# A change to a kernel

A Trainium2 kernel in raw Bass. Each change is traced through the code before it is run; then its result is given, and at the end why.

## The inputs

From the reference program:

~~~python
kernel_name = 'mk_flamingo_gated_d2_seqx_r4_70f2af'
~~~

The reference program's inputs, by name, type and shape:

~~~text
x: float32 [4, 512, 256]
ctx_1024: float32 [4, 64, 256]
mask_1x1xSxS2_ik0: int32 [1, 1, 512, 64]
g_xattn: float32 [2]
g_ffn: float32 [2]
L0_xattn_Wq: float32 [256, 256]
L0_xattn_Wk: float32 [256, 256]
L0_xattn_Wv: float32 [256, 256]
L0_xattn_Wo: float32 [256, 256]
L0_ffn_Wr: float32 [256, 8]
L0_ffn_br: float32 [8]
L0_ffn_W1: float32 [8, 256, 1024]
L0_ffn_b1: float32 [8, 1024]
L0_ffn_W2: float32 [8, 1024, 512]
L0_ffn_b2: float32 [8, 512]
L0_ffn_W3: float32 [8, 512, 256]
L0_ffn_b3: float32 [8, 256]
L1_xattn_Wq_w: float32 [256, 256]
L1_xattn_Wq_b: float32 [256]
L1_xattn_Wk_w: float32 [256, 256]
L1_xattn_Wk_b: float32 [256]
L1_xattn_Wv_w: float32 [256, 256]
L1_xattn_Wv_b: float32 [256]
L1_xattn_Wo_w: float32 [256, 256]
L1_xattn_Wo_b: float32 [256]
L1_ffn_gate_w: float32 [2, 256]
L1_ffn_w1: float32 [2, 256, 1024]
L1_ffn_b1: float32 [2, 1024]
L1_ffn_w2: float32 [2, 1024, 256]
L1_ffn_b2: float32 [2, 256]
L1_ffn_sw1: float32 [256, 1024]
L1_ffn_sb1: float32 [1024]
L1_ffn_sw2: float32 [1024, 256]
L1_ffn_sb2: float32 [256]
~~~

## The kernel

This version passes the check below. Parts that the changes do not touch are left out, as marked.

~~~python
import numpy as np
from contextlib import ExitStack
import concourse.bass as bass
from concourse import mybir
F32 = mybir.dt.float32
F32R = mybir.dt.float32r
BF16 = mybir.dt.bfloat16
I32 = mybir.dt.int32
ALU = mybir.AluOpType
ACT = mybir.ActivationFunctionType
AX = mybir.AxisListType
B, S, D = 4, 512, 256
# ... lines 13 to 16 left out
T = B * S
NT = T // P
TB = S // P
# ... lines 20 to 25 left out
SLOT = 256
# ... lines 27 to 37 left out
def mm3(nc, out, wh, wl, xh, xl, start, stop):
    nc.tensor.matmul(out, wh, xh, start=start, stop=False)
    nc.tensor.matmul(out, wh, xl, start=False, stop=False)
    return nc.tensor.matmul(out, wl, xh, start=False, stop=stop)
def layernorm_stats(nc, link, x_tiles, st, mv, var, half, tmp, rstd, shift):
    n = len(x_tiles)
    for i, x in enumerate(x_tiles):
        last = nc.vector.bn_stats(st[:, i, :], x)
    link(last)
    for i in range(n):
        last = nc.vector.bn_aggr(mv[:, i, :], st[:, i, :])
    link(last)
    link(nc.vector.tensor_scalar(var, mv[:, :, 1], EPS, None, ALU.add))
    nc.vector.tensor_scalar(half, mv[:, :, 1], EPS, -0.5, ALU.add, ALU.mult)
    link(nc.vector.tensor_scalar(rstd.bitcast(I32), var.bitcast(I32), 1, None, ALU.logical_shift_right))
    link(nc.vector.tensor_scalar(rstd.bitcast(I32), rstd.bitcast(I32), -1.0, float(RSQRT_SEED), ALU.mult, ALU.add))
    for _ in range(3):
        link(nc.vector.tensor_tensor(tmp, rstd, rstd, ALU.mult))
        link(nc.vector.tensor_tensor(tmp, tmp, half, ALU.mult))
        link(nc.vector.scalar_tensor_tensor(out=rstd, in0=tmp, scalar=1.5, in1=rstd, op0=ALU.add, op1=ALU.mult))
    return nc.vector.scalar_tensor_tensor(out=shift, in0=mv[:, :, 0], scalar=-1.0, in1=rstd, op0=ALU.mult, op1=ALU.mult)
def attention_phase(nc, k, L, io):
    soft = L == 1
    E = E1 if soft else E0
    ctx = ExitStack()
    with ctx:
        def sb(name, shape, dt=F32):
            return ctx.enter_context(nc.sbuf_tensor(f"{name}_{L}", shape, dt))
        def sem(name):
            return ctx.enter_context(nc.semaphore(f"{name}_{L}"))
# ... lines 68 to 79 left out
        qT_hi = sb("qT_hi", [P, 2, C, S], F32R)
        qT_lo = sb("qT_lo", [P, 2, C, S], F32R)
        oT_hi = sb("oT_hi", [P, C, S], F32R)
        oT_lo = sb("oT_lo", [P, C, S], F32R)
        rw = sb("rw", [P, C, E])
        xrT = sb("xrT", [P, C, S]) if not soft else None
        ctx_hi, ctx_lo = (sb(n, [P, C, B, 2, KEYS], F32R) for n in ("ctx_hi", "ctx_lo"))
        if soft:
# ... lines 88 to 91 left out
            bo_hi = sb("bo_hi", [P, D], F32R)
            bo_lo = sb("bo_lo", [P, D], F32R)
            ones_r = sb("ones_r", [P, P], F32R)
# ... lines 95 to 100 left out
            pT = sb("pT", [P, PAIRS, S])
            ctx_raw = sb("ctx_raw", [P, C, B, KEYS])
            den, rden = sb("den", [P, 2, HEADS]), sb("rden", [P, 2, HEADS])
            yg = w_raw[:, 0:2].rearrange("p w c d -> p (w c) d")
        else:
            ctx_raw = sb("ctx_raw", [P, C, B, KEYS])
            br = sb("br", [P, E])
            prob = sb("prob", [P, 3, S])
# ... lines 109 to 113 left out
        n1_ok, t1_done, th1_ok, tl1_ok = (sem(n) for n in ("n1_ok", "t1_done", "th1_ok", "tl1_ok"))
        n2_ok, t2_done, th2_ok, st1_ok, st2_ok = (sem(n) for n in ("n2_ok", "t2_done", "th2_ok", "st1_ok", "st2_ok"))
        q_done, qh_ok, ql_ok = sem("q_done"), sem("qh_ok"), sem("ql_ok")
        s_done, p_ok, pv_done, ol_ok = (sem(n) for n in ("s_done", "p_ok", "pv_done", "ol_ok"))
        y_done, y_used, lg_done, lg_ok = (sem(n) for n in ("y_done", "y_used", "lg_done", "lg_ok"))
        if soft:
            cl_ok, mx_ok, sub_ok, sum_ok, nm_ok, pt_done, pc_ok, oh_ok, rw_ok, tl2_ok, yg_ok = (
                sem(n) for n in ("cl_ok", "mx_ok", "sub_ok", "sum_ok", "nm_ok", "pt_done", "pc_ok", "oh_ok", "rw_ok", "tl2_ok", "yg_ok"))
        else:
            x_ld = [sem(f"x_ld{b}") for b in range(B - 1)]
            x_ld.append(x_ld[-1])
            i_ok, mk_ok, tg_ok, g_ld, z_ok, z_st = (sem(n) for n in ("i_ok", "mk_ok", "tg_ok", "g_ld", "z_ok", "z_st"))
# ... lines 126 to 132 stand in the diff
            if not soft:
                sp.dma_start(k["x"][:, 0:TB, :], io["x"][0]).then_inc(x_ld[0], 16)
                sp.dma_start(ctx_raw[:], io["ctx"]).then_inc(ctx_ld, 16)
                sp.dma_start(w_raw[:], io["wa"][L]).then_inc(w_ld, 16)
                for b in range(1, B):
# ... lines 138 to 140 left out
                sp.dma_start(rw[:], io["rw"][L]).then_inc(c_ld, 16)
# ... lines 142 to 152 left out
            else:
                sp.dma_start(ctx_raw[:], io["ctx"]).then_inc(ctx_ld, 16)
                sp.dma_start(w_raw[:], io["wa"][L]).then_inc(w_ld, 16)
# ... lines 156 to 159 left out
                sp.dma_start(rw[:], io["rw"][L]).then_inc(c_ld, 16)
        @block.gpsimd
        def _(pool):
            if soft:
                def gather(b):
                    if b:
                        pool.wait_ge(st1_ok, b)
                    for i in range(TB):
                        t = b * TB + i
                        pool.indirect_dma_start(out=yg[:, i, :], out_offset=None, in_=k["ys0"],
                                                in_offset=bass.IndirectOffsetOnAxis(ap=k["pos0"][:, t:t + 1], axis=0)).then_inc(yg_ok, 16)
# ... lines 171 to 185 stand in the diff
                                                rden[:, (n - 1) % 2, :, None].to_broadcast([P, HEADS, KEYS]), ALU.mult).then_inc(nm_ok, 1)
            else:
                nc.gpsimd.memset(k["ident"][:], 0.0).then_inc(i_ok, 1)
                nc.gpsimd.memset(k["head_rows"][:], 1.0).then_inc(i_ok, 1)
                nc.gpsimd.memset(k["below"][:], 1.0).then_inc(i_ok, 1)
# ... lines 191 to 204 left out
        def _(act):
            act.wait_ge(ctx_ld, 16)
            nc.scalar.activation(ctx_hi[:], ctx_raw[:, :, :, None, :].to_broadcast([P, C, B, 2, KEYS]), ACT.Copy).then_inc(ctxh_ok, 1)
            act.wait_ge(w_ld, 16)
            for w in range(4):
                nc.scalar.activation(w_hi[:, w], w_raw[:, w], ACT.Copy).then_inc(wh_ok, 1)
            if not soft:
# ... lines 212 to 217 left out
            if soft:
# ... lines 219 to 221 left out
            else:
                last = nc.scalar.activation(kT[:], ps[:, 4:6, 0:B * KEYS], ACT.Copy)
            last.then_inc(kT_ok, 1)
            act.wait_ge(kT_ok, 1)
            if not soft:
                act.wait_ge(mk_ok, 3)
            def spread(c):
                for h in range(HPC):
                    nc.scalar.activation(kz_hi[:, :, c, h * KEYS:(h + 1) * KEYS],
                                         kT[:, c, :].rearrange("p (b n) -> p b n", b=B), ACT.Copy,
                                         scale=k["head_rows"][:, h:h + 1]).then_inc(kzh_ok, 1)
            def input_hi(b):
                act.wait_ge(t1_done, b + 1)
                nc.scalar.activation(k["xT_hi"][:, :, b * S:(b + 1) * S], ps[:, 0:2, :], ACT.Copy).then_inc(th1_ok, 1)
            def q_hi(b):
                act.wait_ge(q_done, b + 1)
                if b >= 2:
                    act.wait_ge(s_done, (TB if soft else PAIRS) * (b - 1))
                if soft:
                    for m in range(C):
                        last = nc.scalar.activation(qT_hi[:, b % 2, m], ps[:, 2 + m, :], ACT.Identity, bias=bq[:, m:m + 1])
                else:
                    last = nc.scalar.activation(qT_hi[:, b % 2], ps[:, 2:4, :], ACT.Copy)
                last.then_inc(qh_ok, 1)
            def norm_1(b):
                act.wait_ge(st1_ok, b + 1)
                if b:
                    act.wait_ge(t1_done, b)
                for i in range(TB):
                    last = nc.scalar.activation(xq[:, i, :], k["x"][:, b * TB + i, :], ACT.Identity,
                                                bias=ln_shift[:, 0, i:i + 1], scale=ln_rstd[:, 0, i:i + 1])
                last.then_inc(n1_ok, 1)
            def norm_2(b):
                act.wait_ge(st2_ok, b + 1)
                for i in range(TB):
                    last = nc.scalar.activation(k["xn"][:, b * TB + i, :], k["x"][:, b * TB + i, :], ACT.Identity,
                                                bias=ln_shift[:, 1, i:i + 1], scale=ln_rstd[:, 1, i:i + 1])
                last.then_inc(n2_ok, 1)
            spread(0)
            if soft:
                norm_1(0)
            input_hi(0)
# ... lines 264 to 269 stand in the diff
                def attend(b, pairs):
                    for j in pairs:
                        n = b * PAIRS + j
                        act.wait_ge(s_done, n + 1)
                        if n >= 3:
                            act.wait_ge(pv_done, n - 2)
                        nc.scalar.activation(prob[:, n % 3, :], ps[:, 4 + n % 2, :], ACT.Sigmoid, scale=SCALE).then_inc(p_ok, 1)
                for s in range(B + 1):
                    if s + 1 < B:
                        input_hi(s + 1)
                    if s < B:
                        attend(s, range(0, PAIRS // 2))
                    if s >= 1:
                        norm_2(s - 1)
                    if s + 1 < B:
                        q_hi(s + 1)
                    if s < B:
                        attend(s, range(PAIRS // 2, PAIRS))
                    if s + 2 < B:
                        norm_1(s + 2)
                    if s >= 1:
                        act.wait_ge(t2_done, s)
                        if s > 1:
                            act.wait_ge(lg_done, s - 1)
                        nc.scalar.activation(xrT[:], ps[:, 0:2, :], ACT.Copy).then_inc(th2_ok, 1)
            else:
                for n in range(TICKS):
                    b, r = divmod(n, TB)
                    if 1 <= n < NT + 1:
                        act.wait_ge(sub_ok, n)
                        nc.scalar.activation(sc[:, (n - 1) % 3], sc[:, (n - 1) % 3], ACT.Exp, scale=SCALE).then_inc(p_ok, 1)
                    if 2 <= n < NT + 2:
                        act.wait_ge(pt_done, n - 1)
                        if (n - 2) % TB == 0 and n > 2:
                            act.wait_ge(pv_done, (n - 2) // TB)
# ... lines 305 to 326 stand in the diff
            def link(ins):
                chain[0] += 1
                ins.then_inc(dve_chain, 1)
                dve.wait_ge(dve_chain, chain[0])
            def statistics(b, kind, done, used):
                if b:
                    dve.wait_ge(used, b)
                layernorm_stats(nc, link, [k["x"][:, t, :] for t in range(b * TB, (b + 1) * TB)], ln_st, ln_mv, ln_var[:],
                                ln_half[:], ln_tmp[:], ln_rstd[:, kind], ln_shift[:, kind]).then_inc(done, 1)
                dve.wait_ge(done, b + 1)
# ... lines 337 to 347 stand in the diff
            def norm_2(b):
                statistics(b, 1, st2_ok, n2_ok)
            def input_lo(b, th, tl):
                dve.wait_ge(th, b + 1)
                nc.vector.tensor_tensor(k["xT_lo"][:, :, b * S:(b + 1) * S], ps[:, 0:2, :],
                                        f32(k["xT_hi"][:, :, b * S:(b + 1) * S]), ALU.subtract).then_inc(tl, 1)
            def q_lo(b):
                dve.wait_ge(qh_ok, b + 1)
                if soft:
                    for m in range(C):
                        last = nc.vector.scalar_tensor_tensor(out=qT_lo[:, b % 2, m], in0=ps[:, 2 + m, :], scalar=bq[:, m:m + 1],
                                                              in1=f32(qT_hi[:, b % 2, m]), op0=ALU.add, op1=ALU.subtract)
                else:
                    last = nc.vector.tensor_tensor(qT_lo[:, b % 2], ps[:, 2:4, :], f32(qT_hi[:, b % 2]), ALU.subtract)
                last.then_inc(ql_ok, 1)
            def output_parts(b, c):
                if b and c == 0:
                    dve.wait_ge(y_done, TB * b)
# ... lines 366 to 371 stand in the diff
                for i in range(TB):
                    n = b * TB + i
                    dve.wait_ge(y_done, n + 1)
                    nc.vector.scalar_tensor_tensor(out=k["x"][:, n, :], in0=ps[:, 2 + n % 2, 0:D], scalar=k["tg"][:, L:L + 1],
                                                   in1=k["x"][:, n, :], op0=ALU.mult, op1=ALU.add).then_inc(y_used, 1)
# ... lines 377 to 383 stand in the diff
                    last = nc.vector.tensor_tensor(k["lg0"][:, b * TB:(b + 1) * TB, :], lg, br[:, None, :].to_broadcast([P, TB, E]), ALU.add)
                last.then_inc(lg_ok, 1)
            def weights_lo(w):
                dve.wait_ge(wh_ok, w + 1)
                nc.vector.tensor_tensor(w_lo[:, w], w_raw[:, w], f32(w_hi[:, w]), ALU.subtract).then_inc(wl_ok, 1)
            def spread_lo(c):
                for h in range(HPC):
                    dve.wait_ge(kzh_ok, c * HPC + h + 1)
                    nc.vector.scalar_tensor_tensor(out=kz_lo[:, :, c, h * KEYS:(h + 1) * KEYS],
                                                   in0=kT[:, c, :].rearrange("p (b n) -> p b n", b=B), scalar=k["head_rows"][:, h:h + 1],
                                                   in1=f32(kz_hi[:, :, c, h * KEYS:(h + 1) * KEYS]),
                                                   op0=ALU.mult, op1=ALU.subtract).then_inc(kzl_ok, 1)
# ... lines 396 to 401 left out
            if not soft:
                norm_1(0)
            weights_lo(WQ)
            weights_lo(WO)
            if soft:
                norm_1(0)
            dve.wait_ge(c_ld, CLD)
            if soft:
                link(nc.vector.tensor_copy(rw_hi[:], rw[:]))
                link(nc.vector.tensor_copy(bo_hi[:], bo[:]))
                link(nc.vector.memset(cap[:, 0, :], 1.0))
                nc.vector.tensor_tensor(rw_lo[:], rw[:], f32(rw_hi[:]), ALU.subtract).then_inc(rw_ok, 1)
                nc.vector.tensor_tensor(bo_lo[:], bo[:], f32(bo_hi[:]), ALU.subtract).then_inc(rw_ok, 1)
                nc.vector.tensor_copy(ones_r[:].rearrange("p (a n) -> p a n", a=2), cap[:, 0:1, :].to_broadcast([P, 2, KEYS])).then_inc(rw_ok, 1)
                dve.wait_ge(rw_ok, 3)
                link(nc.vector.tensor_scalar(cap[:], mask_i[:], 0.0, HUGE - MASKED, ALU.not_equal, ALU.mult))
                link(nc.vector.tensor_scalar(cap[:], cap[:], MASKED, None, ALU.add))
            dve.wait_ge(vz0, 2 if soft else 1)
            for b in range(B):
                dve.wait_ge(vp_done, b + 1)
                src = ps[:, 6 + b % 2, 0:D].rearrange("p (j a d) -> p j a d", a=2, d=HD)
                for a in range(2):
                    r = slice(a * KEYS, (a + 1) * KEYS)
                    if soft:
                        last = nc.vector.tensor_tensor(vz[r, b, :, a * HD:(a + 1) * HD], src[r, :, a, :],
                                                       bv[r, :].rearrange("p (j a d) -> p j a d", a=2, d=HD)[:, :, a, :], ALU.add)
                    else:
                        last = nc.vector.tensor_copy(vz[r, b, :, a * HD:(a + 1) * HD], src[r, :, a, :])
                last.then_inc(vz_ok, 1)
            spread_lo(0)
            input_lo(0, th1_ok, tl1_ok)
# ... lines 433 to 438 stand in the diff
                        input_lo(s + 1, th1_ok, tl1_ok)
                    if s >= 1:
                        norm_2(s - 1)
                    if s < B:
                        output_parts(s, 0)
                    if s + 1 < B:
                        q_lo(s + 1)
                    if s + 2 < B:
                        norm_1(s + 2)
                    if s < B:
                        output_parts(s, 1)
                        residual(s)
                    if s >= 1:
                        logits(s - 1)
            else:
                for n in range(TICKS):
                    b, r = divmod(n, TB)
                    if n < NT:
# ... lines 457 to 465 left out
                        nc.vector.tensor_reduce(top[:, n % 2], sc[:, n % 3], AX.X, ALU.max).then_inc(mx_ok, 1)
                    if 1 <= n < NT + 1:
                        dve.wait_ge(p_ok, n)
                        if n >= 3:
# ... lines 470 to 493 stand in the diff
                pe.wait_ge(n1_ok, b + 1)
                if b:
                    pe.wait_ge(tl1_ok, b)
                if not soft and b >= 3:
                    pe.wait_ge(th2_ok, b - 2)
                for c in range(C):
                    for i in range(TB):
                        last = nc.tensor.transpose(ps[:, c, i * P:(i + 1) * P], xq[:, i, c * P:(c + 1) * P], k["ident"][:])
                last.then_inc(t1_done, 1)
            def q_proj(b):
                pe.wait_ge(tl1_ok, b + 1)
                pe.wait_ge(wl_ok, WQ + 1)
                if b:
                    pe.wait_ge(ql_ok, b)
                if not soft:
                    if b >= 2:
                        pe.wait_ge(y_used, TB * (b - 1))
# ... lines 511 to 517 stand in the diff
                        last = mm3(nc, ps[:, 2 + m, :], w_hi[:, WQ, c, w], w_lo[:, WQ, c, w],
                                   k["xT_hi"][:, c, b * S:(b + 1) * S], k["xT_lo"][:, c, b * S:(b + 1) * S], c == 0, c == C - 1)
                last.then_inc(q_done, 1)
            def project(b):
                pe.wait_ge(ol_ok, (1 if soft else C) * (b + 1))
# ... lines 523 to 538 stand in the diff
                    for i in range(TB):
                        last = nc.tensor.transpose(ps[:, c, i * P:(i + 1) * P], k["xn"][:, b * TB + i, c * P:(c + 1) * P], k["ident"][:])
                last.then_inc(t2_done, 1)
            def logits(b):
                pe.wait_ge(tl2_ok if soft else th2_ok, b + 1)
# ... lines 544 to 550 stand in the diff
                            last = nc.tensor.matmul(o, xrT[:, c, i * P:(i + 1) * P], rw[:, c, :], start=c == 0, stop=c == C - 1)
                last.then_inc(lg_done, 1)
            def attend(b, pairs):
                for j in pairs:
                    n = b * PAIRS + j
                    if j < PAIRS:
# ... lines 557 to 559 left out
                        mm3(nc, ps[:, 4 + n % 2, :], kz_hi[:, b, c, o:o + P], kz_lo[:, b, c, o:o + P],
                            qT_hi[:, b % 2, c], qT_lo[:, b % 2, c], True, True).then_inc(s_done, 1)
                    if j:
                        jj = j - 1
                        pe.wait_ge(p_ok, n)
                        if jj % 4 == 0 and b:
                            pe.wait_ge(ol_ok, C * (b - 1) + jj // 4 + 1)
                        r = 2 * HD * (jj % 4)
                        nc.tensor.matmul(ps[r:r + 2 * HD, 6 + jj // 4, :], vz[:, b, jj, :], prob[:, (n - 1) % 3, :],
                                         start=True, stop=True).then_inc(pv_done, 1)
            def scores(n):
                b, i = divmod(n, TB)
                if i == 0:
                    pe.wait_ge(ql_ok, b + 1)
                if n:
                    pe.wait_ge(cl_ok, n)
                t = slice(i * P, (i + 1) * P)
                for c in range(C):
                    last = mm3(nc, ps[:, 6 + c, :], qT_hi[:, b % 2, c, t], qT_lo[:, b % 2, c, t],
                               kz_hi[:, b, c, :], kz_lo[:, b, c, :], True, True)
                last.then_inc(s_done, 1)
# ... lines 581 to 583 left out
                    pe.wait_ge(pc_ok, n)
                for j in range(PAIRS):
                    last = nc.tensor.transpose(ps[:, 4 + j // 4, (j % 4) * P:(j % 4 + 1) * P],
                                               sc[:, n % 3, 2 * j:2 * j + 2, :].rearrange("p h n -> p (h n)"), k["ident"][:])
                last.then_inc(pt_done, 1)
# ... lines 589 to 597 stand in the diff
                last.then_inc(pv_done, 1)
            pe.wait_ge(wl_ok, WK + 1)
            pe.wait_ge(ctxl_ok, 1)
            for m in range(C):
                for c in range(C):
                    w = slice(m * P, (m + 1) * P)
                    last = mm3(nc, ps[:, 4 + m, 0:B * KEYS], w_hi[:, WK, c, w], w_lo[:, WK, c, w],
# ... lines 605 to 607 left out
            for b in range(B):
                if b >= 2:
                    pe.wait_ge(vz_ok, b - 1)
                if b == 2:
                    if not soft:
                        pe.wait_ge(i_ok, 5)
                        pe.wait_ge(mk_ok, 3)
                    input_T(0)
                for c in range(C):
                    last = mm3(nc, ps[:, 6 + b % 2, 0:D], ctx_hi[:, c, b].rearrange("p t n -> p (t n)"),
# ... lines 618 to 620 left out
            if soft:
# ... lines 622 to 626 left out
            if not soft:
                for s in range(B + 1):
                    if s + 1 < B:
                        input_T(s + 1)
                    if s == 0:
                        pe.wait_ge(ql_ok, 1)
                    if s < B:
                        pe.wait_ge(ql_ok, s + 1)
# ... lines 635 to 639 left out
                    if s >= 1:
                        pe.wait_ge(tl1_ok, min(s + 2, B))
                        if s >= 2:
                            pe.wait_ge(th2_ok, s - 1)
                        rows_T(s - 1)
                    if s < B:
                        pe.wait_ge(ql_ok, min(s + 2, B))
                        if s >= 2:
                            pe.wait_ge(lg_ok, s - 1)
                        project(s)
                    if s >= 1:
                        pe.wait_ge(y_used, TB * min(s + 1, B))
                        if s >= 2:
# ... lines 653 to 681 stand in the diff
        self.meta_ok, self.pos_ok = meta_ok, pos_ok
def routing_steps(nc, k, L, sb, sem):
    E = E1 if L else E0
    lg, pos, meta, xs = (k[f"{n}{L}"] for n in ("lg", "pos", "meta", "xs"))
    top = sb("top", [P, NT])
    eq = sb("eq", [P, NT, E])
    rank = sb("rank", [P, E])
    oh = sb("oh", [P, NT, E])
    oh_b = sb("oh_b", [P, NT, E], BF16)
    tot = sb("tot", [P, E, NT])
    inside = sb("inside", [P, E, NT])
    upto = sb("upto", [P, E, NT])
# ... lines 694 to 701 left out
    place = sb("place", [P, NT, E])
    posf = sb("posf", [P, NT])
    chain_s, consts, oh_ok, pre_ok, pos_ok, scat, meta_ok = (
        sem(n) for n in ("r_chain", "consts", "oh_ok", "pre_ok", "pos_ok", "scat", "meta_ok"))
    if L:
        exp_step = sem("exp_step")
    ps = k["ps"]
    def on_pool(pool):
# ... lines 710 to 721 left out
        for t in range(NT):
            pool.indirect_dma_start(out=xs, out_offset=bass.IndirectOffsetOnAxis(ap=pos[:, t:t + 1], axis=0),
                                    in_=k["xn"][:, t, :], in_offset=None).then_inc(scat, 16)
        pool.wait_ge(scat, 16 * NT)
    def on_act(act):
        if L:
            act.wait_ge(exp_step, 1)
            nc.scalar.activation(eq[:], eq[:], ACT.Exp).then_inc(exp_step, 1)
    def on_dve(dve, between=lambda step: None):
        chain = [0]
        def link(ins):
            chain[0] += 1
            ins.then_inc(chain_s, 1)
            dve.wait_ge(chain_s, chain[0])
        def first_best(src):
            link(nc.vector.tensor_reduce(top[:], src, AX.X, ALU.max))
            link(nc.vector.tensor_tensor(eq[:], src, top[:, :, None].to_broadcast([P, NT, E]), ALU.is_ge))
            link(nc.vector.tensor_tensor(eq[:], eq[:], rank[:, None, :].to_broadcast([P, NT, E]), ALU.mult))
            link(nc.vector.tensor_reduce(top[:], eq[:], AX.X, ALU.max))
            link(nc.vector.tensor_tensor(oh[:], eq[:], top[:, :, None].to_broadcast([P, NT, E]), ALU.is_ge))
        dve.wait_ge(consts, E + T // SLOT + 6)
        if L:
            link(nc.vector.tensor_reduce(top[:], lg[:], AX.X, ALU.max))
            nc.vector.tensor_tensor(eq[:], lg[:], top[:, :, None].to_broadcast([P, NT, E]), ALU.subtract).then_inc(exp_step, 1)
            dve.wait_ge(exp_step, 2)
            link(nc.vector.tensor_copy(lg[:], eq[:]))
        first_best(lg[:])
        nc.vector.tensor_copy(oh_b[:], oh[:]).then_inc(oh_ok, 1)
        between(0)
        dve.wait_ge(pre_ok, 1)
        link(nc.vector.tensor_copy(tot[:], ps[:, 1, 0:NT * E].rearrange("p (t e) -> p e t", e=E)))
        link(nc.vector.tensor_tensor_scan(upto[:].rearrange("p e t -> p (e t)"), inside[:].rearrange("p e t -> p (e t)"),
                                          tot[:].rearrange("p e t -> p (e t)"), 0.0, ALU.mult, ALU.add))
        link(nc.vector.tensor_tensor(over[:], upto[:, :, NT - 1:NT].to_broadcast([P, E, T // SLOT]),
                                     step[:, None, :].to_broadcast([P, E, T // SLOT]), ALU.is_gt))
        link(nc.vector.tensor_reduce(slots[:], over[:], AX.X, ALU.add))
        link(nc.vector.tensor_scalar(some[:], slots[:], 0.0, None, ALU.is_gt))
        link(nc.vector.tensor_tensor_scan(ends[:, 1:E + 1], ones[:], slots[:], 0.0, ALU.mult, ALU.add))
        link(nc.vector.tensor_tensor_scan(seen[:, 1:E + 1], ones[:], some[:], 0.0, ALU.mult, ALU.add))
        link(nc.vector.scalar_tensor_tensor(out=word[:], in0=ends[:, 1:E + 1], scalar=float(1 << BITS), in1=ends[:, 0:E],
                                            op0=ALU.mult, op1=ALU.add))
        link(nc.vector.scalar_tensor_tensor(out=word[:], in0=seen[:, 0:E], scalar=float(1 << 2 * BITS), in1=word[:],
                                            op0=ALU.mult, op1=ALU.add))
# ... lines 765 to 768 left out
        link(nc.vector.tensor_scalar(slots[:], ends[:, 0:E], float(SLOT), float(0 if L else SLOT), ALU.mult, ALU.add))
        link(nc.vector.tensor_tensor(tot[:], tot[:], slots[:, :, None].to_broadcast([P, E, NT]), ALU.add))
        link(nc.vector.tensor_tensor(place[:], ps[:, 0, 0:NT * E].rearrange("p (t e) -> p t e", e=E),
                                     tot[:].rearrange("p e t -> p t e"), ALU.add))
        link(nc.vector.tensor_tensor(place[:], place[:], oh[:], ALU.mult))
        link(nc.vector.tensor_reduce(posf[:], place[:], AX.X, ALU.add))
        nc.vector.tensor_copy(pos[:], posf[:]).then_inc(pos_ok, 1)
    def on_pe(pe):
        pe.wait_ge(oh_ok, 1)
        rows = oh_b[:].rearrange("p t e -> p (t e)")
        nc.tensor.matmul(ps[:, 0, 0:NT * E], k["below"][:], rows, start=True, stop=True)
        nc.tensor.matmul(ps[:, 1, 0:NT * E], k["ones_b"][:], rows, start=True, stop=True).then_inc(pre_ok, 1)
# ... lines 781 to 788 left out
def experts_phase(nc, k, io):
    BL = M1 + M2
    ctx = ExitStack()
    with ctx:
# ... lines 793 to 817 left out
        gelu_ok, hh_ok, hl_ok, y_done, y_used = (sem(n) for n in ("gelu_ok", "hh_ok", "hl_ok", "y_done", "y_used"))
        ps, meta, xs, ys = k["ps"], k["meta0"], k["xs0"], k["ys0"]
# ... lines 820 to 838 left out
        def _(pool):
            def rows_of(scratch, s):
                return scratch[bass.ds((s + 1) * SLOT, SLOT), :].rearrange("(t p) d -> p t d", p=P)
            def slot(s, e=None):
                pool.wait_ge(gt_done, s + 1)
                pool.dma_start(xg[:], rows_of(xs, s + 1)).then_inc(xg_ld, 16)
                pool.wait_ge(y_used, HALVES * s + HALVES)
# ... lines 846 to 865 left out
            pool.wait_ge(y_used, HALVES * n1 + HALVES)
# ... lines 867 to 869 left out
        def _(act):
            def slot(s, v=None):
                for m in range(BL):
# ... lines 873 to 875 left out
                    if v is not None and m in W2_AT:
# ... lines 877 to 879 left out
                        nc.scalar.activation(w2_hi[:, i], w2_raw[:, i], ACT.Copy).then_inc(w2h_ok, 1)
                    if v is not None and m == W3_AT:
                        act.wait_ge(w3_ld, 16 * v + 16)
                        act.wait_ge(y_done, (s + 1) * HALVES + 1)
                        nc.scalar.activation(w3_hi[:], w3_raw[:], ACT.Copy).then_inc(w3h_ok, 1)
                    if m == M1 - 1:
                        transposed(s + 1)
            def transposed(s):
                act.wait_ge(gt_done, s + 1)
                nc.scalar.activation(gT_hi[:], ps[:, 0, :].rearrange("p (c n) -> p c n", c=C), ACT.Copy).then_inc(gh_ok, 1)
# ... lines 890 to 892 left out
            with act.Fori(0, E0) as e:
                n0, n1, v = slots_of(nc, act, meta, e, SLOTS0)
                with act.If(n0 < n1):
# ... lines 896 to 898 left out
                    for h in range(W1Q):
                        w = slice(h * Q1, (h + 1) * Q1)
                        nc.scalar.activation(w1_hi[:, w], w1_raw[:, w], ACT.Copy).then_inc(w1h_ok, 1)
# ... lines 902 to 912 left out
        def _(dve):
# ... lines 914 to 917 left out
            def finish(s, loads):
                dve.wait_ge(b3_ld, 16 * loads)
                dve.wait_ge(y_st, 16 * s + 16)
                for t in range(HALVES):
                    dve.wait_ge(y_done, HALVES * s + t + 2)
                    nc.vector.tensor_tensor(yo[:, t], ps[:, 4 + t, 0:D], b3e[:], ALU.add).then_inc(y_used, 1)
# ... lines 924 to 966 left out
        def _(pe):
# ... lines 968 to 974 left out
            def slot(s, v=None):
                pe.wait_ge(gl_ok, s + 1)
                for m in range(M1):
# ... lines 978 to 980 left out
                    for c in range(C):
                        last = mm3(nc, ps[:, 2 + m % 2, 0:SLOT], w1_hi[:, m, c], w1_lo[:, m, c], gT_hi[:, c], gT_lo[:, c], c == 0, c == C - 1)
                    last.then_inc(hb_done, 1)
                transpose_slot(s + 1)
                for m in range(M2):
# ... lines 986 to 988 left out
                    for j in range(M1):
                        if m == 0:
                            pe.wait_ge(hl_ok, s * BL + j + 3)
                        last = mm3(nc, ps[:, 2 + m % 2, 0:SLOT], w2_hi[:, m, j], w2_lo[:, m, j], h_hi[:, j], h_lo[:, j], j == 0, j == M1 - 1)
# ... lines 993 to 995 left out
                pe.wait_ge(y_used, HALVES * s + 2)
                for j in range(M2):
                    pe.wait_ge(hl_ok, s * BL + M1 + j + 3)
                    for t in range(HALVES):
                        r = slice(t * P, (t + 1) * P)
                        last = mm3(nc, ps[:, 4 + t, 0:D], h_hi[:, M1 + j, r], h_lo[:, M1 + j, r], w3_hi[:, j], w3_lo[:, j], j == 0, j == M2 - 1)
                        if j == M2 - 1:
                            last.then_inc(y_done, 1)
            pe.sem_inc(hb_done, 1)
            pe.sem_inc(y_done, HALVES + 1)
# ... lines 1006 to 1018 left out
def last_ffn_phase(nc, k, io, out):
# ... lines 1020 to 1023 left out
    with ctx:
# ... lines 1025 to 1032 left out
        yg = k["xn"]
# ... lines 1034 to 1051 left out
        relu_ok, hh_ok, hl_ok, y_done, y_used = (sem(n) for n in ("relu_ok", "hh_ok", "hl_ok", "y_done", "y_used"))
        ps, meta, xs, ys = k["ps"], k["meta1"], k["xs1"], k["ys1"]
# ... lines 1054 to 1077 left out
        def _(pool):
            def slot(s):
                pool.wait_ge(gt_done, s + 1)
                pool.dma_start(xg, xs[bass.ds((s + 1) * SLOT, SLOT), :].rearrange("(t p) d -> p t d", p=P)).then_inc(xg_ld, 16)
                pool.wait_ge(y_used, HALVES * (s + PB) + HALVES + 2)
# ... lines 1083 to 1085 left out
            pool.dma_start(ys[SLOTS1 * SLOT:(SLOTS1 + 1) * SLOT, :].rearrange("(t p) d -> p t d", p=P), yg[:, 0:HALVES, :]).then_inc(y_st, 16)
# ... lines 1087 to 1096 left out
            nc.gpsimd.tensor_tensor(tick[:, 1:2], tick[:, 0:1], tick[:, 0:1], ALU.add).then_inc(tick_ok, 1)
            pool.wait_ge(tick_ok, 2)
            for t in range(NT):
                pool.indirect_dma_start(out=yg[:, t, :], out_offset=None, in_=ys,
                                        in_offset=bass.IndirectOffsetOnAxis(ap=k["pos1"][:, t:t + 1], axis=0)).then_inc(got, 16)
        @block.scalar
        def _(act):
            def weights_hi(n):
                act.wait_ge(w_ld[n % 2], 16 * (n // 2 + 1))
                nc.scalar.activation(parts(n)[0], raw[n % 2], ACT.Copy).then_inc(wh_ok, 1)
# ... lines 1107 to 1113 left out
            def transposed(s):
                act.wait_ge(gt_done, s + 1)
                nc.scalar.activation(gT_hi[:], ps[:, 0, :].rearrange("p (c n) -> p c n", c=C), ACT.Copy).then_inc(gh_ok, 1)
# ... lines 1117 to 1136 left out
        def _(dve):
            chain = [0]
            def link(ins):
                chain[0] += 1
                ins.then_inc(chain_s, 1)
                dve.wait_ge(chain_s, chain[0])
# ... lines 1143 to 1158 left out
            def add_shared(q, t, x_tile):
                dve.wait_ge(y_done, HALVES * q + t + 1)
                nc.vector.scalar_tensor_tensor(out=x_tile, in0=ps[:, 4 + t, 0:D], scalar=k["tg"][:, 3:4], in1=x_tile,
                                               op0=ALU.mult, op1=ALU.add).then_inc(y_used, 1)
            def add_routed(t):
                return nc.vector.scalar_tensor_tensor(out=k["x"][:, t, :], in0=yg[:, t, :], scalar=k["tg"][:, 3:4],
                                                      in1=k["x"][:, t, :], op0=ALU.mult, op1=ALU.add)
            dve.sem_inc(hl_ok, 2)
            dve.sem_inc(y_used, 2)
# ... lines 1168 to 1184 left out
            link(nc.vector.tensor_tensor(row[:, 0], b2[:, 0], b2[:, 1], ALU.add))
            link(nc.vector.tensor_tensor(row[:, 0], row[:, 0], b2[:, E1], ALU.add))
            link(nc.vector.tensor_copy(row[:, 1], row[:, 0]))
            dve.wait_ge(row_done, E1)
            for e in range(E1):
                link(nc.vector.tensor_tensor(row[:, e], row[:, e], ps[:, 7 - e, 0:D], ALU.add))
            for e in range(E1):
                n0, n1, _ = slots_of(nc, dve, meta, e, SLOTS1)
                with dve.If(n0 < n1):
                    with dve.Fori(n0, n1) as s:
# ... lines 1195 to 1197 left out
                        for t in range(HALVES):
                            dve.wait_ge(y_done, HALVES * (s + PB) + t + 1)
                            nc.vector.tensor_tensor(yo[:, t], ps[:, 4 + t, 0:D], row[:, e], ALU.add).then_inc(y_used, 1)
# ... lines 1201 to 1207 left out
            dve.wait_ge(y_used, (UNITS - PB + n1) * HALVES + 2)
            dve.wait_ge(got, 16 * NT)
# ... lines 1210 to 1216 left out
            dve.wait_ge(y_used, (UNITS + n1) * HALVES + 2)
            dve.sem_inc(x_ok, TB)
        @block.tensor
        def _(pe):
# ... lines 1221 to 1227 left out
            def unit(q, f, xh, xl, between=lambda: None, weights=None):
                if weights:
                    pe.wait_ge(wl_ok, weights[0])
                for m in range(MH):
                    pe.wait_ge(relu_ok, q * MH + m + 1)
                    w = slice(m * P, (m + 1) * P)
                    for c in range(C):
                        last = mm3(nc, ps[:, 2 + m % 2, 0:SLOT], w1_hi[:, f, c, w], w1_lo[:, f, c, w], xh(c), xl(c), c == 0, c == C - 1)
# ... lines 1236 to 1239 left out
                for t in range(HALVES):
                    pe.wait_ge(y_used, HALVES * q + t + 1)
                    r = slice(t * P, (t + 1) * P)
                    for j in range(MH):
                        if t == 0:
                            pe.wait_ge(hl_ok, q * MH + j + 3)
                        last = mm3(nc, ps[:, 4 + t, 0:D], h_hi[:, j, r], h_lo[:, j, r], w2_hi[:, f, j], w2_lo[:, f, j], j == 0, j == MH - 1)
                    last.then_inc(y_done, 1)
            def shared(q, u, weights=None):
                unit(q, E1, lambda c: k["xT_hi"][:, c, bass.ds(u * SLOT, SLOT)],
# ... lines 1250 to 1255 left out
            for e in range(E1):
                pe.wait_ge(wl_ok, EARLY + 2 * (e + 1))
                pe.wait_ge(rb_ok, e + 1)
                for j in range(MH):
                    last = mm3(nc, ps[:, 6 + e, 0:D], rb_hi[:, j], rb_lo[:, j], w2_hi[:, e, j], w2_lo[:, e, j], j == 0, j == MH - 1)
# ... lines 1261 to 1272 left out
def build(nc, io, out):
    ctx = ExitStack()
    with ctx:
        def sb(name, shape, dt=F32):
            return ctx.enter_context(nc.sbuf_tensor(name, shape, dt))
        k = {
            "ps": ctx.enter_context(nc.psum_tensor("psum", [P, 8, 512], F32)),
            "x": sb("x_res", [P, NT, D]),
            "xn": sb("x_norm", [P, NT, D]),
# ... lines 1282 to 1285 left out
            "g_raw": sb("g_raw", [P, 4]), "tg": sb("tg", [P, 4]),
            "lg0": sb("lg0", [P, NT, E0]), "lg1": sb("lg1", [P, NT, E1]),
            "pos0": sb("pos0", [P, NT], I32), "pos1": sb("pos1", [P, NT], I32),
            "meta0": sb("meta0", [1, E0 + 1], I32), "meta1": sb("meta1", [1, E1 + 1], I32),
        }
        for L, most in ((0, SLOTS0), (1, SLOTS1)):
            for n in ("xs", "ys"):
                k[f"{n}{L}"] = nc.dram_tensor(f"{n}{L}", ((most + 2 - L) * SLOT, D), F32, kind="Internal").ap()
        for L in range(2):
            with ExitStack() as inner:
                def isb(name, shape, dt=F32):
                    return inner.enter_context(nc.sbuf_tensor(f"{name}_{L}", shape, dt))
                if not L:
                    k["zeros"] = isb("zeros", [P, 1024 // P * D])
                k["xT_hi"], k["xT_lo"] = isb("xT_hi", [P, C, T], F32R), isb("xT_lo", [P, C, T], F32R)
                attention_phase(nc, k, L, io)
                if L:
                    last_ffn_phase(nc, k, io, out)
            if not L:
                experts_phase(nc, k, io)
def kernel(**inputs):
# ... lines 1307 to 1351 left out
    return r.results[0]["out_0"].reshape(B, S, D)
~~~

## The check

Each version is built for the chip and then run in the instruction-level simulator with its race detector on. The run must end, and the outputs must be finite and agree with the reference within bounds. A version can fail by a data race, a semaphore race, a deadlock, NaN or inf, wrong values, a read of memory that it has not written, or a refusal by the build. The simulator fills memory that was never written with NaN and refuses most reads of bytes that still belong to an earlier tile. The race detector takes semaphore waits and drains, with what follows from them, as order. Queue order serves between TensorE's matmuls and transposes, except in the row-tile case below; on another engine it does not order a compute instruction's write after an earlier compute instruction's read, whatever the distance. It also counts as data races, when nothing orders them, two engines on one PSUM bank and 32-partition quadrant, reads included; two matmuls from different row tiles of one tiling mode into one bank and quadrant; and two Pool instructions in which different Q7 cores both read or both write the same 16 partitions, the cores being counted from each operand's start partition. A wait on an engine's compute instruction covers its earlier compute instructions. Most reads of SBUF or PSUM bytes last written under another tensor's name are refused, padding included.

## Change 1, to the kernel above

~~~diff
--- before.py
+++ after.py
@@ -126,7 +126,7 @@
         WK, WV, WQ, WO = range(4)
         ps = k["ps"]
         CLD = 16 * (6 if soft else 2)
-        TICKS = NT + TB + 3
+        TICKS = NT + 2 * TB + 3
         block = ctx.enter_context(nc.Block())
         @block.sync
         def _(sp):
@@ -171,15 +171,15 @@
                 nc.gpsimd.memset(bo[:], 0.0).then_inc(vz0, 1)
                 nc.gpsimd.memset(vz[:], 0.0).then_inc(vz0, 1)
                 pool.wait_ge(wl_ok, WV + 1)
-                gather(0)
-                gather(1)
+                for b in range(3):
+                    gather(b)
                 for n in range(NT + 1):
                     if n < NT:
                         pool.wait_ge(mx_ok, n + 1)
                         nc.gpsimd.tensor_tensor(sc[:, n % 3], sc[:, n % 3], top[:, n % 2, :, None].to_broadcast([P, HEADS, KEYS]),
                                                 ALU.subtract).then_inc(sub_ok, 1)
-                        if n % TB == 1 and n // TB + 2 < B:
-                            gather(n // TB + 2)
+                        if n % TB == 1 and n // TB + 3 < B:
+                            gather(n // TB + 3)
                     if n:
                         pool.wait_ge(sum_ok, n)
                         nc.gpsimd.tensor_tensor(sc[:, (n - 1) % 3], sc[:, (n - 1) % 3],
@@ -264,6 +264,8 @@
             spread(1)
             norm_1(1)
             q_hi(0)
+            if soft:
+                input_hi(1)
             if not soft:
                 act.wait_ge(g_ld, 16)
                 nc.scalar.activation(k["tg"][:], k["g_raw"][:], ACT.Tanh).then_inc(tg_ok, 1)
@@ -305,22 +307,24 @@
                         i = (n - 2) % TB
                         nc.scalar.activation(pT[:, :, i * P:(i + 1) * P], ps[:, 4:6, :].rearrange("p a (j q) -> p (a j) q", q=P),
                                              ACT.Copy).then_inc(pc_ok, 1)
-                    if r == 0 and b + 1 < B:
-                        input_hi(b + 1)
-                    if r == 1 and b + 1 < B:
-                        q_hi(b + 1)
-                    if r == 1 and 0 <= b - 2 < B:
-                        act.wait_ge(t2_done, b - 1)
-                        nc.scalar.activation(k["xT_hi"][:, :, (b - 2) * S:(b - 1) * S], ps[:, 0:2, :], ACT.Copy).then_inc(th2_ok, 1)
-                    if r == 1 and b + 2 < B:
-                        norm_1(b + 2)
-                    if r == 2 and 0 <= b - 1 < B:
-                        act.wait_ge(pv_done, b)
-                        if b >= 2:
-                            act.wait_ge(y_done, TB * (b - 1))
-                        nc.scalar.activation(oT_hi[:], ps[:, 2:4, :], ACT.Copy).then_inc(oh_ok, 1)
-                    if r == 3 and 0 <= b - 1 < B:
-                        norm_2(b - 1)
+                    if r == 0 and 0 <= b - 3 < B:
+                        act.wait_ge(t2_done, b - 2)
+                        nc.scalar.activation(k["xT_hi"][:, :, (b - 3) * S:(b - 2) * S], ps[:, 0:2, :], ACT.Copy).then_inc(th2_ok, 1)
+                    if r == 1:
+                        if b + 1 < B:
+                            q_hi(b + 1)
+                        if b + 2 < B:
+                            norm_1(b + 2)
+                    if r == 2 and 0 <= b - 2 < B:
+                        norm_2(b - 2)
+                    if r == 3:
+                        if b + 2 < B:
+                            input_hi(b + 2)
+                        if 0 <= b - 1 < B:
+                            act.wait_ge(pv_done, b)
+                            if b >= 2:
+                                act.wait_ge(y_done, b - 1)
+                            nc.scalar.activation(oT_hi[:], ps[:, 2:4, :], ACT.Copy).then_inc(oh_ok, 1)
         @block.vector
         def _(dve):
             chain = [0]
@@ -337,11 +341,8 @@
             def norm_1(b):
                 if soft:
                     dve.wait_ge(yg_ok, 16 * TB * (b + 1))
-                    for i in range(TB):
-                        t = b * TB + i
-                        last = nc.vector.scalar_tensor_tensor(out=k["x"][:, t, :], in0=yg[:, i, :], scalar=k["tg"][:, 2:3],
-                                                              in1=k["x"][:, t, :], op0=ALU.mult, op1=ALU.add)
-                    link(last)
+                    xb = k["x"][:, b * TB:(b + 1) * TB, :]
+                    link(nc.vector.scalar_tensor_tensor(out=xb, in0=yg, scalar=k["tg"][:, 2:3], in1=xb, op0=ALU.mult, op1=ALU.add))
                 else:
                     dve.wait_ge(x_ld[b], 16 if b < B - 2 else 32)
                 statistics(b, 0, st1_ok, n1_ok)
@@ -366,6 +367,12 @@
                 dve.wait_ge(pv_done, b * PAIRS + (c + 1) * PAIRS // C)
                 link(nc.vector.tensor_copy(oT_hi[:, c], ps[:, 6 + c, :]))
                 nc.vector.tensor_tensor(oT_lo[:, c], ps[:, 6 + c, :], f32(oT_hi[:, c]), ALU.subtract).then_inc(ol_ok, 1)
+            def residual_batch(b):
+                dve.wait_ge(y_done, b + 1)
+                xb = k["x"][:, b * TB:(b + 1) * TB, :]
+                nc.vector.scalar_tensor_tensor(out=xb, in0=ps[:, 0:2, :].rearrange("p a (t d) -> p (a t) d", d=D), scalar=k["tg"][:, L:L + 1],
+                                               in1=xb, op0=ALU.mult, op1=ALU.add).then_inc(y_used, 1)
+                dve.wait_ge(y_used, b + 1)
             def residual(b):
                 if b == 0 and not soft:
                     dve.wait_ge(tg_ok, 1)
@@ -377,7 +384,7 @@
                 dve.wait_ge(y_used, (b + 1) * TB)
             def logits(b):
                 dve.wait_ge(lg_done, b + 1)
-                lg = ps[:, 2, 0:TB * E].rearrange("p (i e) -> p i e", e=E)
+                lg = ps[:, 0 if soft else 2, 0:TB * E].rearrange("p (i e) -> p i e", e=E)
                 if soft:
                     last = nc.vector.tensor_copy(k["lg1"][:, b * TB:(b + 1) * TB, :], lg)
                 else:
@@ -433,6 +440,8 @@
             spread_lo(1)
             norm_1(1)
             q_lo(0)
+            if soft:
+                input_lo(1, th1_ok, tl1_ok)
             if not soft:
                 for s in range(B + 1):
                     if s + 1 < B:
@@ -470,24 +479,25 @@
                             dve.wait_ge(nm_ok, n - 2)
                         link(nc.vector.tensor_reduce(den[:, n % 2], sc[:, (n - 1) % 3], AX.X, ALU.add))
                         nc.vector.reciprocal(rden[:, (n - 1) % 2], den[:, n % 2]).then_inc(sum_ok, 1)
-                    if r == 0 and b + 1 < B:
-                        input_lo(b + 1, th1_ok, tl1_ok)
+                    if r == 0:
+                        if 0 <= b - 3 < B:
+                            input_lo(b - 3, th2_ok, tl2_ok)
+                        if b + 2 < B:
+                            norm_1(b + 2)
                     if r == 1:
                         if b + 1 < B:
                             q_lo(b + 1)
                         if 0 <= b - 2 < B:
-                            input_lo(b - 2, th2_ok, tl2_ok)
+                            residual_batch(b - 2)
+                            norm_2(b - 2)
+                    if r == 2 and 0 <= b - 3 < B:
+                        logits(b - 3)
+                    if r == 3:
                         if b + 2 < B:
-                            norm_1(b + 2)
-                    if r == 2:
-                        if 0 <= b - 2 < B:
-                            logits(b - 2)
+                            input_lo(b + 2, th1_ok, tl1_ok)
                         if 0 <= b - 1 < B:
                             dve.wait_ge(oh_ok, b)
                             nc.vector.tensor_tensor(oT_lo[:], ps[:, 2:4, :], f32(oT_hi[:]), ALU.subtract).then_inc(ol_ok, 1)
-                    if r == 3 and 0 <= b - 1 < B:
-                        residual(b - 1)
-                        norm_2(b - 1)
         @block.tensor
         def _(pe):
             def input_T(b):
@@ -511,7 +521,7 @@
                     if b >= 3:
                         pe.wait_ge(lg_ok, b - 2)
                 elif b >= 3:
-                    pe.wait_ge(y_used, TB * (b - 2))
+                    pe.wait_ge(ol_ok, b - 2)
                 for m in range(C):
                     for c in range(C):
                         w = slice(m * P, (m + 1) * P)
@@ -523,16 +533,21 @@
                 pe.wait_ge(wl_ok, 4)
                 for i in range(TB):
                     n = b * TB + i
-                    if n >= 2:
-                        pe.wait_ge(y_used, n - 1)
+                    if soft:
+                        o = ps[:, i // 2, (i % 2) * D:(i % 2 + 1) * D]
+                    else:
+                        o = ps[:, 2 + n % 2, 0:D]
+                        if n >= 2:
+                            pe.wait_ge(y_used, n - 1)
                     for c in range(C):
                         t = slice(i * P, (i + 1) * P)
-                        last = mm3(nc, ps[:, 2 + n % 2, 0:D], oT_hi[:, c, t], oT_lo[:, c, t],
+                        last = mm3(nc, o, oT_hi[:, c, t], oT_lo[:, c, t],
                                    w_hi[:, WO, c, :], w_lo[:, WO, c, :], c == 0, c == C - 1 and not soft)
                     if soft:
-                        nc.tensor.matmul(ps[:, 2 + n % 2, 0:D], ones_r[:], bo_hi[:], start=False, stop=False)
-                        last = nc.tensor.matmul(ps[:, 2 + n % 2, 0:D], ones_r[:], bo_lo[:], start=False, stop=True)
-                    last.then_inc(y_done, 1)
+                        nc.tensor.matmul(o, ones_r[:], bo_hi[:], start=False, stop=False)
+                        last = nc.tensor.matmul(o, ones_r[:], bo_lo[:], start=False, stop=True)
+                    if not soft or i == TB - 1:
+                        last.then_inc(y_done, 1)
             def rows_T(b):
                 pe.wait_ge(n2_ok, b + 1)
                 for c in range(C):
@@ -544,7 +559,7 @@
                 for i in range(TB):
                     t = slice(b * S + i * P, b * S + (i + 1) * P)
                     for c in range(C):
-                        o = ps[:, 2, i * E:(i + 1) * E]
+                        o = ps[:, 0 if soft else 2, i * E:(i + 1) * E]
                         if soft:
                             last = mm3(nc, o, k["xT_hi"][:, c, t], k["xT_lo"][:, c, t], rw_hi[:, c, :], rw_lo[:, c, :], c == 0, c == C - 1)
                         else:
@@ -589,9 +604,6 @@
             def weighted(b):
                 pe.wait_ge(pc_ok, TB * (b + 1))
                 pe.wait_ge(ql_ok, min(b + 3, B))
-                if b:
-                    pe.wait_ge(y_used, TB * b)
-                    pe.wait_ge(lg_ok, b)
                 for j in range(PAIRS):
                     r, c = 2 * HD * (j % 4), j // 4
                     last = nc.tensor.matmul(ps[r:r + 2 * HD, 2 + c, :], vz[:, b, j, :], pT[:, j, :], start=True, stop=True)
@@ -653,29 +665,39 @@
                             pe.wait_ge(lg_ok, s - 1)
                         logits(s - 1)
             else:
+                input_T(1)
+                scores(0)
                 for n in range(TICKS):
                     b, r = divmod(n, TB)
-                    if n < NT:
-                        scores(n)
+                    if r == 2 and 0 <= b - 1 < B:
+                        weighted(b - 1)
                     if 2 <= n < NT + 2:
                         probs_T(n - 2)
-                    if r == 0 and b + 1 < B:
-                        input_T(b + 1)
-                    if r == 1:
+                    if n + 1 < NT:
+                        scores(n + 1)
+                    if r == 0:
                         if b + 1 < B:
                             q_proj(b + 1)
                         if 0 <= b - 2 < B:
                             pe.wait_ge(tl1_ok, min(b + 2, B))
-                            rows_T(b - 2)
-                    if r == 2:
-                        if 0 <= b - 2 < B:
-                            pe.wait_ge(ql_ok, min(b + 2, B))
-                            pe.wait_ge(y_used, TB * (b - 1))
-                            logits(b - 2)
-                        if 0 <= b - 1 < B:
-                            weighted(b - 1)
-                    if r == 3 and 0 <= b - 1 < B:
-                        project(b - 1)
+                            if b >= 3:
+                                pe.wait_ge(tl2_ok, b - 2)
+                            project(b - 2)
+                    if r == 1 and 0 <= b - 3 < B:
+                        pe.wait_ge(y_used, min(b - 1, B))
+                        logits(b - 3)
+                    if r == 2 and b + 2 < B:
+                        if b >= 2:
+                            pe.wait_ge(y_used, b - 1)
+                        if b >= 3:
+                            pe.wait_ge(lg_ok, b - 2)
+                        input_T(b + 2)
+                    if r == 3 and 0 <= b - 2 < B:
+                        pe.wait_ge(tl1_ok, min(b + 3, B))
+                        pe.wait_ge(y_used, b - 1)
+                        if b >= 3:
+                            pe.wait_ge(lg_ok, b - 2)
+                        rows_T(b - 2)
 class Routing:
     def __init__(self, pool, act, dve, pe, meta_ok, pos_ok):
         self.pool, self.act, self.dve, self.pe = pool, act, dve, pe
~~~

### Trace

1. Hunks in order.
- TICKS becomes 16+8+3 = 27 (TB=4, NT=16, B=4), so n runs 0..26.
- Pool: gathers 0, 1, 2 come before the loop; gather(3) is at n=1.
- ACT: input_hi(1) before the loop. In the loop: th2 copy at r0 (b-3), q_hi and norm_1 at r1, norm_2(b-2) at r2, input_hi(b+2) and oT_hi at r3; the y_done count is now per batch.
- DVE: norm_1 adds in one instruction; residual_batch reads banks 0,1; soft logits read bank 0; schedule moved.
- PE: q_proj(3) waits ol_ok; project writes banks 0,1 and increments y_done once; logits use bank 0; weighted drops its y_used and lg_ok waits; scores run one tick ahead; schedule moved.

2. Operands. `yg` is `w_raw[:, 0:2]` seen as [P,4,256], the same shape as `xb`. The PSUM view "p a (t d) -> p (a t) d" gives steps 512 and 256, which merge evenly into [P,4,256], with one PSUM tensor input. Project's `o` for i=0..3 is bank 0 low half, bank 0 high half, then bank 1 the same way: 1 KiB each, inside one bank. Its group i=1 starts after i=0 has ended, so `start` clears bits only and i=0's data stays, as the Trainium skill says on PSUM accumulation. All are legal.

3. PE timetable: weighted(0..3) at n=6,10,14,18; q_proj(1..3) at 0,4,8; input_T(2),(3) at 2,6; project(0..3) at 8,12,16,20; rows_T at 11,15,19,23; logits at 13,17,21,25. ACT: th2 at 12,16,20,24; norm_2 at 10,14,18,22; oT_hi at 7,11,15,19. DVE: input_lo th2 at 12..24; residual_batch and norm_2 at 9,13,17,21; logits at 14,18,22,26. The last is n=26, inside TICKS=27, so no batch is lost.

4. Prologue. Can it stall? PE input_T(1) needs n1_ok 2 and tl1_ok 1. ACT norm_1(1) needs st1_ok 2 and t1_done 1, both earlier. ACT then does q_hi(0) and input_hi(1) (t1_done 2); DVE does q_lo(0) and input_lo(1). scores(0) needs ql_ok 1. Lines 618 to 620 and 622 to 626 are unseen; q_proj(0) is presumably there. Nothing in the order shown closes a cycle.

5. Gathers. gather(2) waits `st1_ok, 2`, which DVE norm_1(1) gives before its loop; norm_1(1) needs yg_ok 128 from gather(1), already issued. DVE norm_1(2) at n=0 needs yg_ok 192 and n1_ok 2, both available. Pool n=1 waits mx_ok 2 (DVE n=1, ahead of its later work), then st1_ok 3 from DVE n=0. norm_1(3) at DVE n=4 needs 256. Each gather starts after the previous total was consumed, so the shared yg_ok count is unambiguous and the yg overwrite is ordered.

6. Early ticks. PE n=0: scores(1) needs cl_ok 1 (DVE n=0, before norm_1). q_proj(1) needs tl1_ok 2 and ql_ok 1. ACT n=1: q_hi(1), then norm_1(2) with st1_ok 3 and t1_done 2. PE n=2: input_T(2) needs n1_ok 3 and tl1_ok 2. ACT and DVE n=3 give th1_ok and tl1_ok 3. PE n=3: scores(4) needs ql_ok 2 from DVE n=1. PE n=4: q_proj(2) needs tl1_ok 3. At n=3 DVE first needs s_done 4, issued in PE n=2 before input_T(2). No cycle.

7. n=5 to 8. PE n=6 begins with weighted(0): pc_ok 4 comes from ACT n=5, whose pt_done 4 was met in PE n=5; ql_ok 3 comes from DVE n=5. ACT n=6 waits pv_done 1, issued before probs_T(4). input_T(3) needs n1_ok 4 (ACT n=5) and tl1_ok 3. ACT n=7 does input_hi(3), then oT_hi; DVE n=7 matches, giving tl1_ok 4 and ol_ok 1. PE n=8: q_proj(3) needs exactly those and ql_ok 3; project(0) needs tl1_ok 4 and ol_ok 1.

8. Banks 2,3 after the removed waits. Soft projections and logits no longer use them, leaving q and weighted. weighted(0) follows ql_ok 3; q_proj(3) follows ol_ok 1; weighted(1) at n=10 needs ql_ok 4, given at DVE n=9 before residual_batch(0). Does weighted(2) overwrite batch 1 while it is being read? It names no ol_ok, but project(1) at PE n=12 waits ol_ok 2 first. weighted(3) likewise stands after project(2), ol_ok 3. Ordered.

9. Banks 0,1. project(0) follows tl1_ok 4. rows_T(0) at n=11 waits y_used 1 (DVE n=9) and n2_ok 1 (ACT n=10). project(1) waits tl2_ok 1: DVE n=12 needs th2_ok 1, ACT n=12 needs t2_done 1 from PE n=11. ACT's earlier pt_done 11 is met by probs_T(10), which PE n=12 issues before project. logits(0) at n=13 waits y_used 2, from DVE n=13 after y_done 2. rows_T(1) at n=15 waits lg_ok 1 and y_used 2. Middle trip: project(2) tl2_ok 2, logits(1) y_used 3, rows_T(2) lg_ok 2. Last: project(3) tl2_ok 3, logits(2) y_used min(4,4), rows_T(3) at n=23 lg_ok 3, logits(3) at n=25 tl2_ok 4. Every ACT or DVE reader is waited for before the next write; no two engines share a bank unordered.

10. oT buffers. ACT at n=11 waits y_done 1 (PE n=8), at n=15 y_done 2 (n=12), at n=19 y_done 3 (n=16). DVE oT_lo follows oh_ok, so both are free of PE reads.

11. x, xn, xT. residual_batch(b) writes x after y_done b+1, which follows ACT's norm_1 read through n1_ok and PE. Its `dve.wait_ge(y_used, b + 1)` orders the statistics. The th2 copy overwrites xT_hi after t2_done, issued behind q_proj of that batch on the PE queue, where MATMULs complete in program order. For ln_rstd kind 1, statistics waits n2_ok b, given a tick group earlier.

12. qT and sc. q_hi(2) waits s_done 4, q_hi(3) s_done 8, both already passed. scores(n) still stands after probs_T(n-3). Lines 457 to 465 and 581 to 583 are unseen; a wait on the transpose that frees sc[:, n%3] would be for n-2, met in PE tick n-1 before scores(n). den and rden reuse closes through nm_ok n-2, since Pool took sum_ok n-2 before that increment.

13. Weighing. Arithmetic is unchanged, the timetable completes by n=26, and no fault was found. The riskiest new access is weighted(2) writing banks 2,3 without its own ol_ok wait; project(1)'s `pe.wait_ge(ol_ok, ...)` earlier in the same PE queue closes it. What remains uncertain lies in the unseen lines. The forecast is a pass.

Verdict before the run: it passes the check (chance of passing: 86 in 100).

### Result

The version passed the check.

## Why change 1 passed

A near version read memory that it had not written, or went out of bounds:

~~~text
RuntimeError: Attempt to read data for sbuf tensor lg1 (id: 15) accessed memory that's partially uninitialized
~~~

From that version to this one:

~~~diff
--- before.py
+++ after.py
@@ -127,5 +127,5 @@
         ps = k["ps"]
         CLD = 16 * (6 if soft else 2)
-        TICKS = NT + 2 * TB + 2
+        TICKS = NT + 2 * TB + 3
         block = ctx.enter_context(nc.Block())
         @block.sync
~~~

In the soft phase, each batch now trails its scores by longer, so the loop must run long enough to drain batch 3. With TB = 4 and NT = 16, `TICKS = NT + 2 * TB + 3` gives 27 trips, n = 0 to 26.

TensorE issues logits(3) under `if r == 1 and 0 <= b - 3 < B`, at n = 25. VectorE copies them under `if r == 2 and 0 <= b - 3 < B`, at n = 26, the last trip. That call is the only shown write of `k["lg1"][:, b * TB:(b + 1) * TB, :]` for b = 3 before routing reads `lg[:]`.

The near version's `NT + 2 * TB + 2` is 26 trips, so n stops at 25. TensorE still fills bank 0, but the VectorE copy never runs and rows 12 to 15 of `lg1` stay unwritten. Routing then reads the whole of `lg[:]`, likely first in its `tensor_reduce` over `lg[:]`, and the message names `lg1` as "partially uninitialized". No wait hangs, because nothing in the loop waits for `lg_ok` 4. The deciding rule comes from the check and the message: bytes must be written before they are read.

On a chip. No chip run of this version is shown, and a pass in the simulator leaves that open.

The trace in hindsight. The forecast was right. Step 3 decided it: logits on VectorE at 14, 18, 22, 26, with "The last is n=26, inside TICKS=27". Recounted, that is exact with no trip to spare, and the near version breaks precisely there. Step 13 names weighted(2) as the riskiest access; its closure holds, since project(1) at n = 12 waits ol_ok 2 before weighted(2) at n = 14. Step 4 rested on left-out lines for q_proj(0) ("presumably there"), step 6 for the cl_ok increment, and step 12 guessed at the wait that frees `sc`. The pass settles all three for the simulator.

To carry over. When a change to a software-pipelined loop moves a stage to a later tick, compute for every engine the tick of the last batch's final stage and compare it with the trip count. A trip too few can drop only the last consumer's write without any hang.
